# Shared-expert gate and up projections (step U) move from the score PSUM ring to the wide two-bank PSUM ring

A Trainium2 kernel in raw Bass, reviewed for correctness before it was run.

## The reference

~~~python
import numpy as np
import jax
import jax.numpy as jnp
def _softmax(x, axis=-1):
    return jax.nn.softmax(x, axis=axis)
def _gelu(x):
    return jax.nn.gelu(x, approximate=True)
def _silu(x):
    return jax.nn.silu(x)
def _sigmoid(x):
    return jax.nn.sigmoid(x)
def _layernorm(x, axis=-1, eps=1e-05):
    m = jnp.mean(x, axis=axis, keepdims=True)
    v = jnp.var(x, axis=axis, keepdims=True)
    return (x - m) / jnp.sqrt(v + eps)
def _scatter_add(tgt, idx, src, axis=0):
    return tgt.at[idx].add(src)
def _segment_sum(src, seg, n):
    return jax.ops.segment_sum(src, seg, n)
kernel_name = 'mk_sandwich_d1_jaxref_r8_130b8c'
def setup_inputs(seed: int=0):
    np.random.seed(seed)
    _w = jnp.asarray
    def _L0_attn_setup():
        import jax, jax.numpy as jnp
        import numpy as np
        import math
        B, T, C, NH = (4, 256, 128, 16)
        HS = C // NH
        def rope_cache(dim, max_pos):
            half = dim // 2
            inv_freq = 1.0 / 10000.0 ** (jnp.arange(half, dtype=jnp.float32) * 2.0 / dim)
            ang = jnp.arange(max_pos, dtype=jnp.float32)[:, None] * inv_freq[None, :]
            return (jnp.cos(ang), jnp.sin(ang))
        def apply_rope(x, cos, sin):
            x0 = x[..., 0::2]
            x1 = x[..., 1::2]
            c = cos[None, None, :, :]
            s = sin[None, None, :, :]
            r0 = x0 * c - x1 * s
            r1 = x0 * s + x1 * c
            return jnp.stack([r0, r1], axis=-1).reshape(x.shape)
        key = jax.random.key(seed)
        ks = jax.random.split(key, 5)
        sc = 1.0 / math.sqrt(C)
        return {'x': jax.random.normal(ks[0], (B, T, C), jnp.float32), 'Wq': jax.random.normal(ks[1], (C, C), jnp.float32) * sc, 'bq': jnp.zeros((C,), jnp.float32), 'Wk': jax.random.normal(ks[2], (C, C), jnp.float32) * sc, 'bk': jnp.zeros((C,), jnp.float32), 'Wv': jax.random.normal(ks[3], (C, C), jnp.float32) * sc, 'bv': jnp.zeros((C,), jnp.float32), 'Wp': jax.random.normal(ks[4], (C, C), jnp.float32) * sc, 'bp': jnp.zeros((C,), jnp.float32)}
    _L0_attn_in = _L0_attn_setup()
    def _L0_ffn_setup():
        import jax, jax.numpy as jnp
        import numpy as np
        DIM = 128
        INTER = 176
        N_EXPERTS = 16
        TOPK = 2
        N_SHARED = 2
        SHARED_INTER = N_SHARED * INTER
        ROUTE_SCALE = 1.0
        key = jax.random.key(seed)
        ks = jax.random.split(key, 16)
        s = 0.02
        return {'x': jax.random.normal(ks[0], (2, 256, DIM), dtype=jnp.float32), 'gate_w': jax.random.normal(ks[1], (DIM, N_EXPERTS), dtype=jnp.float32) * s, 'gate_b': jnp.zeros((N_EXPERTS,), dtype=jnp.float32), 'w1': jax.random.normal(ks[2], (N_EXPERTS, DIM, INTER), dtype=jnp.float32) * s, 'b1': jnp.zeros((N_EXPERTS, INTER), dtype=jnp.float32), 'w3': jax.random.normal(ks[3], (N_EXPERTS, DIM, INTER), dtype=jnp.float32) * s, 'b3': jnp.zeros((N_EXPERTS, INTER), dtype=jnp.float32), 'w2': jax.random.normal(ks[4], (N_EXPERTS, INTER, DIM), dtype=jnp.float32) * s, 'b2': jnp.zeros((N_EXPERTS, DIM), dtype=jnp.float32), 'sw1': jax.random.normal(ks[5], (DIM, SHARED_INTER), dtype=jnp.float32) * s, 'sb1': jax.random.normal(ks[6], (SHARED_INTER,), dtype=jnp.float32) * s, 'sw3': jax.random.normal(ks[7], (DIM, SHARED_INTER), dtype=jnp.float32) * s, 'sb3': jax.random.normal(ks[8], (SHARED_INTER,), dtype=jnp.float32) * s, 'sw2': jax.random.normal(ks[9], (SHARED_INTER, DIM), dtype=jnp.float32) * s, 'sb2': jax.random.normal(ks[10], (DIM,), dtype=jnp.float32) * s}
    _L0_ffn_in = _L0_ffn_setup()
    _d = {'L0_attn_x': _L0_attn_in['x'], 'L0_attn_Wq': _L0_attn_in['Wq'], 'L0_attn_bq': _L0_attn_in['bq'], 'L0_attn_Wk': _L0_attn_in['Wk'], 'L0_attn_bk': _L0_attn_in['bk'], 'L0_attn_Wv': _L0_attn_in['Wv'], 'L0_attn_bv': _L0_attn_in['bv'], 'L0_attn_Wp': _L0_attn_in['Wp'], 'L0_attn_bp': _L0_attn_in['bp'], 'L0_ffn_gate_w': _L0_ffn_in['gate_w'], 'L0_ffn_gate_b': _L0_ffn_in['gate_b'], 'L0_ffn_w1': _L0_ffn_in['w1'], 'L0_ffn_b1': _L0_ffn_in['b1'], 'L0_ffn_w3': _L0_ffn_in['w3'], 'L0_ffn_b3': _L0_ffn_in['b3'], 'L0_ffn_w2': _L0_ffn_in['w2'], 'L0_ffn_b2': _L0_ffn_in['b2'], 'L0_ffn_sw1': _L0_ffn_in['sw1'], 'L0_ffn_sb1': _L0_ffn_in['sb1'], 'L0_ffn_sw3': _L0_ffn_in['sw3'], 'L0_ffn_sb3': _L0_ffn_in['sb3'], 'L0_ffn_sw2': _L0_ffn_in['sw2'], 'L0_ffn_sb2': _L0_ffn_in['sb2']}
    _x0 = _d['L0_attn_x']
    _d['L0_attn_x'] = jax.random.normal(jax.random.fold_in(jax.random.key(seed), 1), (16, 512, 128), dtype=_x0.dtype)
    del _x0
    return _d
def reference(L0_attn_x, L0_attn_Wq, L0_attn_bq, L0_attn_Wk, L0_attn_bk, L0_attn_Wv, L0_attn_bv, L0_attn_Wp, L0_attn_bp, L0_ffn_gate_w, L0_ffn_gate_b, L0_ffn_w1, L0_ffn_b1, L0_ffn_w3, L0_ffn_b3, L0_ffn_w2, L0_ffn_b2, L0_ffn_sw1, L0_ffn_sb1, L0_ffn_sw3, L0_ffn_sb3, L0_ffn_sw2, L0_ffn_sb2):
    def _L0_attn_ref(x, Wq, bq, Wk, bk, Wv, bv, Wp, bp):
        import jax, jax.numpy as jnp
        import numpy as np
        import math
        B, T, C, NH = (4, 256, 128, 16)
        HS = C // NH
        def rope_cache(dim, max_pos):
            half = dim // 2
            inv_freq = 1.0 / 10000.0 ** (jnp.arange(half, dtype=jnp.float32) * 2.0 / dim)
            ang = jnp.arange(max_pos, dtype=jnp.float32)[:, None] * inv_freq[None, :]
            return (jnp.cos(ang), jnp.sin(ang))
        def apply_rope(x, cos, sin):
            x0 = x[..., 0::2]
            x1 = x[..., 1::2]
            c = cos[None, None, :, :]
            s = sin[None, None, :, :]
            r0 = x0 * c - x1 * s
            r1 = x0 * s + x1 * c
            return jnp.stack([r0, r1], axis=-1).reshape(x.shape)
        Bx, Tx, Cx = x.shape
        def split_heads(y):
            return y.reshape(Bx, Tx, NH, HS).transpose(0, 2, 1, 3)
        q = split_heads(x @ Wq + bq)
        k = split_heads(x @ Wk + bk)
        v = split_heads(x @ Wv + bv)
        cos, sin = rope_cache(HS, Tx)
        q = apply_rope(q, cos, sin)
        k = apply_rope(k, cos, sin)
        att = jnp.einsum('bhqd,bhkd->bhqk', q, k) * (1.0 / math.sqrt(HS))
        causal = jnp.tril(jnp.ones((Tx, Tx), bool))
        att = jnp.where(causal[None, None, :, :], att, jnp.float32(-10000000000.0))
        att = jax.nn.softmax(att, axis=-1)
        y = jnp.einsum('bhqk,bhkd->bhqd', att, v)
        y = y.transpose(0, 2, 1, 3).reshape(Bx, Tx, Cx)
        return y @ Wp + bp
    def _L0_ffn_ref(x, gate_w, gate_b, w1, b1, w3, b3, w2, b2, sw1, sb1, sw3, sb3, sw2, sb2):
        import jax, jax.numpy as jnp
        import numpy as np
        DIM = 128
        INTER = 176
        N_EXPERTS = 16
        TOPK = 2
        N_SHARED = 2
        SHARED_INTER = N_SHARED * INTER
        ROUTE_SCALE = 1.0
        shape = x.shape
        xf = x.reshape(-1, DIM)
        logits = xf @ gate_w + gate_b
        scores = jax.nn.softmax(logits.astype(jnp.float32), axis=-1)
        top_vals, top_idx = jax.lax.top_k(scores, TOPK)
        weights = (top_vals * ROUTE_SCALE).astype(x.dtype)
        cw = (jax.nn.one_hot(top_idx, N_EXPERTS, dtype=x.dtype) * weights[..., None]).sum(axis=1)
        h = jnp.einsum('td,edh->teh', xf, w1) + b1
        g = jnp.einsum('td,edh->teh', xf, w3) + b3
        a = jax.nn.silu(h) * g
        y = jnp.einsum('teh,ehd,te->td', a, w2, cw) + cw @ b2
        z = jax.nn.silu(xf @ sw1 + sb1) * (xf @ sw3 + sb3) @ sw2 + sb2
        return (y + z).reshape(shape)
    x = L0_attn_x
    x = x + _layernorm(_L0_attn_ref(_layernorm(x, axis=-1), L0_attn_Wq, L0_attn_bq, L0_attn_Wk, L0_attn_bk, L0_attn_Wv, L0_attn_bv, L0_attn_Wp, L0_attn_bp), axis=-1)
    x = x + _layernorm(_L0_ffn_ref(_layernorm(x, axis=-1), L0_ffn_gate_w, L0_ffn_gate_b, L0_ffn_w1, L0_ffn_b1, L0_ffn_w3, L0_ffn_b3, L0_ffn_w2, L0_ffn_b2, L0_ffn_sw1, L0_ffn_sb1, L0_ffn_sw3, L0_ffn_sb3, L0_ffn_sw2, L0_ffn_sb2), axis=-1)
    return x
_drawn_inputs = setup_inputs
def setup_inputs(seed=0):
    import zlib
    import numpy as np
    out = dict(_drawn_inputs(seed))
    spreads = {'L0_attn_bq': (0.0, 0.1),
     'L0_attn_bk': (0.0, 0.1),
     'L0_attn_bv': (0.0, 0.1),
     'L0_attn_bp': (0.0, 0.1),
     'L0_ffn_gate_b': (0.0, 0.1),
     'L0_ffn_b1': (0.0, 0.8),
     'L0_ffn_b3': (0.0, 0.8),
     'L0_ffn_b2': (0.0, 0.1)}
    factors = {'L0_ffn_w1': 2.796, 'L0_ffn_w3': 2.785, 'L0_ffn_sb1': 3.108, 'L0_ffn_sb3': 3.002}
    for name, (base, spread) in spreads.items():
        noise = np.random.default_rng([zlib.crc32(name.encode()), seed]).standard_normal(out[name].shape)
        drawn = base * np.exp(spread * noise) if base else spread * noise
        out[name] = jnp.asarray(drawn.astype(out[name].dtype))
    for name, factor in factors.items():
        out[name] = (out[name] * factor).astype(out[name].dtype)
    return out
~~~

## The kernel before

This version passed the check below.

Parts that the change does not touch are left out, as marked.

~~~python
from contextlib import ExitStack
import numpy as np
import concourse.bass as bass
from concourse import mybir
F32 = mybir.dt.float32
BF16 = mybir.dt.bfloat16
U32 = mybir.dt.uint32
I32 = mybir.dt.int32
ALU = mybir.AluOpType
ACT = mybir.ActivationFunctionType
AX = mybir.AxisListType
P = 128
NT = 4
NH, HS = 16, 8
HG = 4
NG = NH // HG
NPART = 3
ROWS = NPART * NPART * HS
SROWS = ROWS + NPART
TOPK = 2
ROW = P + 4
CAP = 72 * P
BG = 4
ROUND = 4
NEG = -1e30
EPS = 1e-5
def free_ap(ap, dims, offset=0):
    return bass.AP(ap.tensor, ap.offset + offset, [list(ap.ap[0])] + [list(d) for d in dims])
class Steps:
# ... lines 30 to 38 left out
    def closed(self):
        assert self.k == self.per, (self.k, self.per)
def wait(eng, sem, value):
    if isinstance(value, int) and value <= 0:
        return
    eng.wait_ge(sem, value)
P1_UNITS = [(3, (0, 1)), (3, (2, 3)), (2, (0, 1)), (2, (2, 3)), (1, (0, 1, 2, 3)), (0, (0, 1, 2, 3))]
P2_UNITS = ([(0, (h,)) for h in range(HG)] + [(1, (h,)) for h in range(HG)]
            + [(2, (0, 1)), (2, (2, 3))] + [(3, (0, 1, 2, 3))])
P1_N = len(P1_UNITS) * NG
P2_N = len(P2_UNITS)
LN_STEPS = 2 * NT
C_STEPS = LN_STEPS + 1
Z_STEPS = LN_STEPS + NT - 1
SLOTS = [
    "s0 last_v s1 X V last_heads s2 s3 late_p Q cos mask0 Y v0 s4 W s5 K s6 late_p sin0 s7 place sin1 late_p mask1 s8 "
    "s9 U0 mask2 mask3 late_p G0 H0 v1 s10 zstats zrstd M1 v2",
    "s0 s1 sin2 mask0 p s2 s3 p v3 d0 mask1 s4 s5 U1 sin3 p G1 s6 mask2 H1 v0 s7 mask3 Z p d1 s8 p s9 heads d2 stats s10 "
    "v1 v2",
    "s0 p p s1 U2 s2 p residual G2 s3 s4 p R mask0 H2 rstats s5 s6 v3 p p s7 s8 heads mask1 v0 s9 p p v1 rrstd s10 M0 "
    "p mask2 rnormal T d3 mask3 v2",
    "s0 s1 v3 p normal s2 s3 rX s4 p D rstd mask0 s5 p mask1 third0 s6 d4 third1 choose s7 v0 rL second p d5 mask2 s8 "
    "heads mask3 p s9 d6 p chosen rexp s10 d7 v1 v2",
]
LATE = " ".join(SLOTS).split().count("late_p")
OFFSET = dict(stats=4, rstd=4, normal=4, X=3, Q=3, cos=3, sin=3, R=3, T=3, second=3, third=3, V=1, p=1, late_p=0, M0=1, M1=0,
              s=0, v=0, mask=0, heads=0, last_v=-1, last_heads=-1, Y=-1, W=-1, zstats=-1, zrstd=-1, Z=-1, residual=-1,
              rstats=-1, rrstd=-1, rnormal=-1, rX=-1, rL=-1, choose=-1, rexp=-1, chosen=-1,
              K=-2, place=-2, U=-2, G=-2, H=-2, D=-2, d=-2)
FIRST, LAST = -4, 1
WIDE_STEPS = ("V", "X", "Q", "Y", "W", "T", "p", "rX", "rL")
MISC_STEPS = ("heads", "M", "K")
SCORE_STEPS = dict(s=1, U=2, D=1)
class Step:
    def __init__(self, what, offset, group, n):
        self.what, self.offset, self.group, self.n = what, offset, group, n
def schedule():
    steps, passed = [], 0
    for slot, text in enumerate(SLOTS):
        for word in text.split():
            what = word.rstrip("0123456789")
            offset = OFFSET[word] if word in OFFSET else OFFSET[what]
            n = int(word[len(what):] or 0)
            group = slot
            if what in ("last_v", "last_heads"):
                n, group, what = NT - 1, NG - 1, what[len("last_"):]
            elif word == "v3" or what == "heads":
                group = slot - 1
            elif what == "late_p":
                what, n, passed = "p", P1_N - LATE + passed, passed + 1
            elif what == "p":
                n, passed = passed - LATE, passed + 1
            steps.append(Step(what, offset, group, n))
    assert passed == P1_N
    return steps
class Ring:
    def __init__(self, B, uses, buffers):
        self.users, self.at, self.buffers = [], {}, buffers
        for i in range(FIRST, B + LAST + 1):
            for step in STEPS:
                for part in range(uses(step)):
                    if 0 <= i + step.offset < B:
                        self.at[i + step.offset, step, part] = len(self.users)
                        self.users.append((step, i + step.offset, part))
    def buffer(self, b, step, part=0):
        return self.at[b, step, part] % self.buffers
    def before(self, b, step, part=0):
        n = self.at[b, step, part] - self.buffers
        return self.users[n] if n >= 0 else None
STEPS = schedule()
GATE = next(s for s in STEPS if s.what == "rL")
def program(nc, x, Wq, bq, Wk, bk, Wv, bv, Wp, bp, gate_w, gate_b, w1, b1, w3, b3, w2, b2,
            sw1, sb1, sw3, sb3, sw2, sb2, cos, sin, out):
    B, T, C = x.shape
    E, _, INTER = w1.shape
    HALF = INTER // 2
    CH = [(c, min(P, sw1.shape[1] - c)) for c in range(0, sw1.shape[1], P)]
    NCH = len(CH)
    WIDE = 2 * INTER + P
    TS = B * NT * TOPK
    NBLK = -(-(TS + E) // BG) * BG
    NK = NT * TOPK
    SPARE = NBLK - TS
    WIDE_RING = Ring(B, lambda step: int(step.what in WIDE_STEPS), 2)
    SCORE_RING = Ring(B, lambda step: SCORE_STEPS.get(step.what, 0), 2)
    MISC_RING = Ring(B, lambda step: int(step.what in MISC_STEPS), 1)
    assert T == NT * P and C == P and B % 2 == 0
    SCALE = 1.0 / float(np.sqrt(HS))
    ctx = ExitStack()
    with ctx:
        def sb(name, shape, dt=F32):
            return ctx.enter_context(nc.sbuf_tensor(name, shape, dt))
        def sem(name):
            return ctx.enter_context(nc.semaphore(name))
        x1 = nc.dram_tensor("x1_scratch", [B, T, C], F32, kind="Internal").ap()
        shared_d = nc.dram_tensor("shared_scratch", [B, T, C], F32, kind="Internal").ap()
        sorted_d = nc.dram_tensor("sorted_scratch", [E * CAP + SPARE * P, ROW], F32, kind="Internal").ap()
        token_d = nc.dram_tensor("token_scratch", [(TS + 2 * 2 * SPARE) * P, C], F32, kind="Internal").ap()
        parts_d = [nc.dram_tensor(f"parts_scratch{n}", [2, NPART, P, T], BF16, kind="Internal").ap() for n in range(2)]
        wide = [ctx.enter_context(nc.psum_tensor(f"wide{n}", [P, 2, 512], F32)) for n in range(2)]
        score = [ctx.enter_context(nc.psum_tensor(f"score{n}", [P, 512], F32)) for n in range(2)]
        heads_ps = ctx.enter_context(nc.psum_tensor("heads_ps", [P, 512], F32))
        misc = ctx.enter_context(nc.psum_tensor("misc", [P, 512], F32))
# ... lines 142 to 181 left out
        VEXT = NT * NH * 32
# ... lines 183 to 246 left out
        N_SHUFFLE = 2 * NPART * 16
        N_W = 10 * 16
        x_v = x.rearrange("b (t p) c -> b p t c", p=P)
        x1_v = x1.rearrange("b (t p) c -> b p t c", p=P)
        shared_v = shared_d.rearrange("b (t p) c -> b p t c", p=P)
        out_v = out.rearrange("b (t p) c -> b p t c", p=P)
        row = lambda a: a.rearrange("(o n) -> o n", o=1)
        def iterations(eng, body):
            for i in range(FIRST, B + LAST + 1):
                body(i)
        def exists(i, offset):
            return 0 <= i + offset < B
        def wide_free(eng, b, step):
            read_by = dict(V=v_ready, X=xnT_ready, Q=qk_biased, Y=yT_ready, W=z_biased, T=rest_ready,
                           rX=r_xT_ready, rL=r_biased)
            last = WIDE_RING.before(b, step)
            if last is None:
                return
            user, c, _ = last
            if user.what == "p":
                eng.wait_ge(p1_max, c * P1_N + user.n + 1)
            else:
                eng.wait_ge(read_by[user.what], c + 1)
        def score_free(eng, b, step, part=0):
            last = SCORE_RING.before(b, step, part)
            if last is None:
                return
            user, c, which = last
            if user.what == "s":
                eng.wait_ge(exp_done, (c * NG + user.group) * P2_N + user.n + 1)
            elif user.what == "U" and which == 0:
                eng.wait_ge(s_tanh, c * NCH + user.n + 1)
            elif user.what == "U":
                eng.wait_ge(s_gate_biased, c * NCH + user.n + 1)
            else:
                eng.wait_ge(s_out_ready, c + 1)
        def misc_free(eng, b, step):
            last = MISC_RING.before(b, step)
            if last is None:
                return
            user, c, _ = last
            if user.what == "heads":
                eng.wait_ge(y_ready, c * NG + user.group + 1)
            elif user.what == "M":
                eng.wait_ge(m_ready[user.n], c + 1)
            else:
                eng.wait_ge(k_masked, c + 1)
        def apart(eng):
            eng.sem_inc(waits_passed, 1)
        def through(b, e, unit):
            return (unit // 2) * (b - e) + unit
        def until(b, e, unit):
            return (unit // 2) * (b - e)
        block = ctx.enter_context(nc.Block())
        w13_sb = view(qk4, F32, [E, 2 * INTER])
        w2_sb = view(front, F32, [E, 2, P])[0:HALF]
        sw1_sb = sb("sw1_sb", [P, sw1.shape[1]])
        sw3_sb = sb("sw3_sb", [P, sw1.shape[1]])
        sw2_sb = sb("sw2_sb", [P, NCH, P])
        sb1_col = sb("sb1_col", [P, NCH])
        sb1_half = sb("sb1_half", [P, NCH])
        sb3_col = sb("sb3_col", [P, NCH])
        gw_sb = sb("gw_sb", [P, E])
        gb_bc = sb("gb_bc", [P, E])
# ... lines 311 to 332 left out
        zr = [sb(f"zr{n}", [P, NT, ROW]) for n in range(2)]
        hT = sb("hT", [P, T])
        place_e = sb("place_e", [P, NK, E])
        place_f = sb("place_f", [P, NK])
# ... lines 337 to 351 left out
        s_th = [sb(f"s_th{n}", [P, T]) for n in range(2)]
        s_g = [sb(f"s_g{n}", [P, T]) for n in range(2)]
        s_out = sb("s_out", [P, NT, P])
        z_all = view(qk4, F32, [B, NT, P], NH * T)
# ... lines 356 to 367 left out
        NY = 4
# ... lines 369 to 451 left out
        N_FW = 16 * (6 + 2 * NCH)
        N_IDENT = 10
        GROUPS = NBLK // BG
        ROUNDS = GROUPS // ROUND
        assert GROUPS % ROUND == 0 and B == 2 * (ROUNDS - 1) and (E + 1) * CAP < 1 << 24 and B * T <= CAP - P
        token_v = token_d[0:TS * P, :].rearrange("(b t p k) c -> b p t (k c)", b=B, t=NT, p=P)
        def both(eng, sems, rounds, unit):
            for s in sems:
                eng.wait_ge(s, rounds // 2 * unit)
        def rounds(eng, body):
            for r in range(ROUNDS):
                for j in range(ROUND):
                    body(r, j, r == ROUNDS - 1 and j == ROUND - 1)
        @block.sync
        def _(sp):
# ... lines 467 to 538 left out
            for n, at in enumerate(tails):
                sp.dma_start(sorted_d[bass.ds(at, P), :], free_ap(blank[:], [[1, ROW]], n)).then_inc(tails_out, 16)
            sp.wait_ge(s_out_ready, B)
            apart(sp)
# ... lines 543 to 547 left out
            def block_in(r, j):
# ... lines 549 to 557 left out
                for k, at in enumerate(rows):
                    sp.dma_start(e_x[j][:, k, :], sorted_d[bass.ds(at, P), :]).then_inc(e_in[j], 16)
            for j in range(ROUND):
                block_in(0, j)
# ... lines 562 to 587 left out
        def _(pool):
# ... lines 589 to 592 left out
            nc.gpsimd.iota(blank[:], pattern=[[TOPK * P, 2 * SPARE + ROW]], base=(TS - TOPK * P) * P, channel_multiplier=TOPK,
                           allow_small_or_imprecise_dtypes=True).then_inc(ident_ready, 1)
            nc.gpsimd.iota(iota_row[:], pattern=[[P, NBLK]], base=0, channel_multiplier=0,
                           allow_small_or_imprecise_dtypes=True).then_inc(ident_ready, 1)
            nc.gpsimd.iota(region[:], pattern=[[CAP, E]], base=0, channel_multiplier=0,
                           allow_small_or_imprecise_dtypes=True).then_inc(ident_ready, 1)
            nc.gpsimd.affine_select(out=ident[:], in_=ident[:], compare_op=ALU.not_equal, fill=1.0, base=0,
                                    pattern=[[-1, P]], channel_multiplier=1).then_inc(ident_ready, 1)
# ... lines 601 to 604 left out
            nc.gpsimd.iota(iota_e[:], pattern=[[1, E]], base=0, channel_multiplier=0,
                           allow_small_or_imprecise_dtypes=True).then_inc(ident_ready, 1)
            nc.gpsimd.iota(iota_blk[:], pattern=[[1, NBLK]], base=0, channel_multiplier=0,
                           allow_small_or_imprecise_dtypes=True).then_inc(ident_ready, 1)
            nc.gpsimd.affine_select(out=before[:], in_=before[:], compare_op=ALU.is_gt, fill=0.0, base=0,
                                    pattern=[[1, P]], channel_multiplier=-1).then_inc(ident_ready, 1)
# ... lines 611 to 622 left out
            def body(i):
# ... lines 624 to 628 left out
                for step in STEPS:
# ... lines 630 to 639 left out
                    elif step.what == "rnormal":
# ... lines 641 to 643 left out
                        nc.gpsimd.iota(zr[e][:, :, P:P + 1].rearrange("p t c -> p (t c)"), pattern=[[TOPK * P, NT]],
                                       base=b * NT * TOPK * P, channel_multiplier=TOPK,
                                       allow_small_or_imprecise_dtypes=True).then_inc(row_numbered, 1)
                        pool.wait_ge(r_rstd, b + 1)
                        normalised(z, f_mv, f_rstd, zr[e][:, :, 0:P], r_centred, r_normalised, b)
                    elif step.what == "H":
                        f = (b * NCH + n) % 2
                        m = CH[n][1]
                        pool.wait_ge(s_silu, b * NCH + n + 1)
                        pool.wait_ge(s_gate_biased, b * NCH + n + 1)
                        if n == 0:
                            wait(pool, s_down, b)
                        nc.gpsimd.tensor_tensor(s_aT[n], s_h[f][0:m], s_g[f][0:m], ALU.mult).then_inc(s_gated, 1)
                    elif step.what == "d":
                        e = b % 2
# ... lines 659 to 743 left out
        def _(act):
# ... lines 745 to 750 left out
            for w, s in ((sw1_sb[:], sw1), (sw3_sb[:], sw3),
                         (sw2_sb[:, 0:NCH - 1, :], sw2[0:(NCH - 1) * P, :].rearrange("(c h) d -> h c d", h=P)),
                         (sw2_sb[0:CH[-1][1], NCH - 1, :], sw2[CH[-1][0]:, :]),
                         (gw_sb[:], gate_w), (gb_bc[:], row(gate_b).to_broadcast([P, E]))):
                act.dma_start(w, s).then_inc(f_fw, 16)
            for c, (at, m) in enumerate(CH):
                for col, v in ((sb1_col, sb1), (sb3_col, sb3)):
                    act.dma_start(col[0:m, c:c + 1], v[at:at + m].rearrange("(h o) -> h o", o=1)).then_inc(f_fw, 16)
            act.wait_ge(ident_ready, N_IDENT)
            act.dma_start(sorted_d[E * CAP:, :].rearrange("(n p) c -> p n c", p=P),
                          free_ap(blank[:], [[1, SPARE], [1, ROW]], SPARE)).then_inc(spare_filled, 16)
            def body(i):
# ... lines 763 to 777 left out
                for step in STEPS:
# ... lines 779 to 781 left out
                    e = b % 2
                    if step.what in WIDE_STEPS:
                        unit = wide[WIDE_RING.buffer(b, step)]
                    if step.what == "s":
                        kb, hs_ = P2_UNITS[n]
                        u = g * P2_N + n
                        N = T - kb * P
                        act.wait_ge(p2_scores, b * P2_N * NG + u + 1)
                        wait(act, pv_done, (b * NG + g - 1) * NT + kb + 1)
                        nc.scalar.activation(free_ap(prob[kb][:, hs_[0], :], [[1, N * len(hs_)]]),
                                             score[SCORE_RING.buffer(b, step)][:, 0:N * len(hs_)],
                                             ACT.Exp, scale=SCALE).then_inc(exp_done, 1)
                    elif step.what == "v" and n == NT - 1:
                        act.wait_ge(pv_done, (b * NG + g + 1) * NT)
                        wait(act, heads_transposed, b * NG + g)
                        nc.scalar.activation(oT[:], heads_ps[:], ACT.Copy).then_inc(heads_copied, 1)
                    elif step.what == "Y":
                        act.wait_ge(y_transposed, b + 1)
                        wait(act, projected, b)
                        nc.scalar.activation(yT[:], unit[:, 0, :], ACT.Copy).then_inc(yT_ready, 1)
                    elif step.what == "rX":
                        act.wait_ge(r_transposed, b + 1)
                        wait(act, s_gate_up, NCH * b)
                        wait(act, r_logits, b)
                        nc.scalar.activation(hT[:], unit[:, 0, :], ACT.Copy).then_inc(r_xT_ready, 1)
                    elif step.what == "U":
                        f, m = (b * NCH + n) % 2, CH[n][1]
                        act.wait_ge(s_up, b * NCH + n + 1)
                        if b == 0 and n == 0:
                            act.wait_ge(sb1_halved, NCH)
                        wait(act, s_gated, b * NCH + n - 1)
                        h = score[SCORE_RING.buffer(b, step, 0)][0:m, :]
                        nc.scalar.activation(s_h[f][0:m], h, ACT.Identity, bias=sb1_half[0:m, n:n + 1],
                                             scale=0.5).then_inc(s_halved, 1)
                        nc.scalar.activation(s_th[f][0:m], h, ACT.Tanh, bias=sb1_half[0:m, n:n + 1],
                                             scale=0.5).then_inc(s_tanh, 1)
                        act.wait_ge(s_gate_up, b * NCH + n + 1)
                        nc.scalar.activation(s_g[f][0:m], score[SCORE_RING.buffer(b, step, 1)][0:m, :], ACT.Identity,
                                             bias=sb3_col[0:m, n:n + 1]).then_inc(s_gate_biased, 1)
                    elif step.what == "D":
                        act.wait_ge(s_down, b + 1)
                        wait(act, s_stored, 16 * b)
                        nc.scalar.activation(s_out[:], score[SCORE_RING.buffer(b, step)][:].rearrange("p (t c) -> p t c", t=NT),
                                             ACT.Copy).then_inc(s_out_ready, 1)
                    elif step.what == "rexp":
                        act.wait_ge(r_shifted, b + 1)
                        nc.scalar.activation(ex[:], lg[:], ACT.Exp).then_inc(r_exp, 1)
                    elif step.what == "X":
                        act.wait_ge(x_transposed, b + 1)
                        wait(act, v_made, b - 1)
                        wait(act, qk_made, b)
                        nc.scalar.activation(xnT[e][:], unit[:, 0, :], ACT.Copy).then_inc(xnT_ready, 1)
                    elif step.what == "T":
                        act.wait_ge(qk_transposed, b + 1)
                        wait(act, parts_out, 16 * b)
                        nc.scalar.activation(parts[:, :, 0, :], unit[:], ACT.Copy).then_inc(part1_ready, 1)
                    elif step.what == "second":
                        act.wait_ge(rest_ready, b + 1)
                        nc.scalar.activation(parts[:, :, 1, :], rest[:], ACT.Copy).then_inc(part2_ready, 1)
            iterations(act, body)
            def x_back(n, k):
                act.wait_ge(e_transposed, n + 1)
                if not (isinstance(n, int) and n < 2):
                    act.wait_ge(e_up, n - 1)
                nc.scalar.activation(e_xT[k % 2][:], (heads_ps, misc)[k % 2][:, 0:P], ACT.Copy).then_inc(e_xT_ready, 1)
            def a_back(n, k):
                act.wait_ge(e_across, n + 1)
                if not (isinstance(n, int) and n < 2):
                    act.wait_ge(e_down, n - 1)
                nc.scalar.activation(e_aT[k % 2][:], score[k % 2][0:HALF, 0:2 * P].rearrange("p (a b) -> p a b", a=2),
                                     ACT.Copy).then_inc(e_aT_ready, 1)
            def experts(r, j, last):
                for k in range(BG):
                    n = (ROUND * r + j) * BG + k
                    if not (last and k == BG - 1):
                        x_back(n + 1, k + 1)
                    act.wait_ge(e_up, n + 1)
                    if not (isinstance(n, int) and n < 2):
                        act.wait_ge(e_silu, n - 1)
                    nc.scalar.activation(e_th[k % 2][:], wide[k % 2][:, 0, 0:INTER], ACT.Tanh, scale=0.5).then_inc(e_tanh, 1)
                    if not (isinstance(n, int) and n < 1):
                        a_back(n - 1, k + 1)
            x_back(0, 0)
            rounds(act, experts)
            a_back(NBLK - 1, 1)
            for b in range(B):
                act.wait_ge(c_shift, b + 1)
                for t in range(NT):
                    nc.scalar.activation(z_all[:, b, t, :], z_all[:, b, t, :], ACT.Identity, bias=c_nmr[b % 2][:, t:t + 1],
                                         scale=c_rstd[b % 2][:, t:t + 1]).then_inc(c_normal, 1)
        @block.vector
        def _(dve):
# ... lines 874 to 913 left out
            def over_tiles(ap, step, inner):
                return free_ap(ap, [[step, NT]] + inner)
            def shifted_logits(b, unit):
                dve.wait_ge(r_logits, b + 1)
                gs.round(b)
# ... lines 919 to 988 left out
            def body(i):
                if i == -2:
                    splits()
                for step in STEPS:
# ... lines 993 to 1007 left out
                    elif step.what == "G":
                        f, m = (b * NCH + n) % 2, CH[n][1]
                        dve.wait_ge(s_halved, b * NCH + n + 1)
                        dve.wait_ge(s_tanh, b * NCH + n + 1)
                        nc.vector.scalar_tensor_tensor(out=s_h[f][0:m], in0=s_th[f][0:m], scalar=1.0, in1=s_h[f][0:m],
                                                       op0=ALU.add, op1=ALU.mult).then_inc(s_silu, 1)
# ... lines 1014 to 1058 left out
                    elif step.what == "T":
                        dve.wait_ge(part1_ready, b + 1)
                        wait(dve, part3_ready, 2 * b)
                        nc.vector.tensor_tensor(rest[:], unit[:], parts[:, :, 0, :], ALU.subtract).then_inc(rest_ready, 1)
                    elif step.what == "p":
                        j, hs_ = P1_UNITS[n % len(P1_UNITS)]
# ... lines 1065 to 1067 left out
                        L = (j + 1) * P
# ... lines 1069 to 1088 left out
                    elif step.what == "W":
# ... lines 1090 to 1092 left out
                        wait(dve, r_centred, b)
                        nc.vector.tensor_tensor(z[:], unit[:, 0, :].rearrange("p (t c) -> p t c", t=NT),
                                                free_ap(bp_bc[:], [[0, NT], [1, P]]), ALU.add).then_inc(z_biased, 1)
                    elif step.what == "zstats":
# ... lines 1097 to 1112 left out
            def experts(r, j, last):
                for k in range(BG):
# ... lines 1115 to 1122 left out
                    dve.wait_ge(e_silu, n + 1)
                    if not (isinstance(n, int) and n < 2):
                        dve.wait_ge(e_across, n - 1)
                    nc.vector.scalar_tensor_tensor(out=e_a[k % 2][:], in0=e_s[k % 2][:], scalar=0.5,
# ... lines 1127 to 1130 left out
                    elif j >= 1:
                        expert_out(n - 2, k + BG - 2, r, j - 1)
                    elif not (isinstance(r, int) and r < 1):
                        expert_out(n - 2, k + BG - 2, r - 1, ROUND - 1)
            rounds(dve, experts)
# ... lines 1136 to 1151 left out
                nc.vector.tensor_scalar(c_vareps[b % 2][:], c_mv[b % 2][:].rearrange("p t s -> p (t s)")[:, 1:2 * NT:2], EPS, None,
                                        ALU.add).then_inc(c_varied, 1)
            def shift(b):
                dve.wait_ge(c_rooted, b + 1)
                if b >= 2:
                    dve.wait_ge(c_normal, NT * (b - 1))
                nc.vector.scalar_tensor_tensor(out=c_nmr[b % 2][:], in0=c_mv[b % 2][:].rearrange("p t s -> p (t s)")[:, 0:2 * NT:2],
                                               scalar=-1.0, in1=c_rstd[b % 2][:], op0=ALU.mult, op1=ALU.mult).then_inc(c_shift, 1)
            for b in range(B):
                combine(b)
                if b >= 1:
                    shift(b - 1)
            shift(B - 1)
        @block.tensor
        def _(pe):
            pe.wait_ge(weights_in, N_W)
            pe.wait_ge(ident_ready, N_IDENT)
            pe.wait_ge(filled, 4)
            def tables():
                pe.wait_ge(r_chosen, B)
                pe.wait_ge(heads_copied, B * NG)
                counts = chosen[B % 2][:, NK, :]
                nc.tensor.matmul(heads_ps[0:E, 0:1], counts, onesb[:, 0:1], start=True, stop=True)
                nc.tensor.matmul(wide[0][:, 0, 0:E], onesb[:], counts, start=True, stop=True).then_inc(p_total, 1)
                pe.wait_ge(p_blocks, 1)
                nc.tensor.matmul(wide[0][0:E, 1, 0:1], upto[:], nblk_b[:], start=True, stop=True).then_inc(p_ends, 1)
                pe.wait_ge(p_past, 1)
                nc.tensor.matmul(wide[1][:, 0, 0:NBLK], onesb[0:E, :], past[:], start=True, stop=True)
                nc.tensor.matmul(wide[1][:, 1, 0:NBLK], spare_b[:], past[:], start=True, stop=True).then_inc(p_experts, 1)
            def body(i):
                for step in STEPS:
                    if not exists(i, step.offset):
                        continue
                    b, g, n = i + step.offset, step.group, step.n
                    e = b % 2
                    if step.what in WIDE_STEPS:
                        unit = wide[WIDE_RING.buffer(b, step)]
                        wide_free(pe, b, step)
                    if step.what == "K":
                        pe.wait_ge(r_chosen, b + 1)
                        if b == 0:
                            pe.wait_ge(carry_cleared, 1)
                            pe.wait_ge(region_ready, 1)
                        misc_free(pe, b, step)
                        o = misc[:, 0:NK * E]
                        every = lambda ap, count: free_ap(ap, [[0, count], [1, E]])
                        nc.tensor.matmul(o, onesb[0:1, :], every(regionb[0:1, :], NK), start=True, stop=False)
                        nc.tensor.matmul(o, before[:], chosen[e][:, 0:NK, :].rearrange("p c e -> p (c e)"), start=False, stop=False)
                        for c in range(NK - 1):
                            nc.tensor.matmul(o[:, (c + 1) * E:], onesb[:], every(chosen[e][:, c, :], NK - 1 - c), start=False, stop=False)
                        nc.tensor.matmul(o, onesb[:], every(chosen[e][:, NK, :], NK), start=False, stop=True).then_inc(k_ranked, 1)
                    elif step.what == "U":
                        at, m = CH[n]
                        if n == 0:
                            pe.wait_ge(r_xT_ready, b + 1)
                            if b == 0:
                                pe.wait_ge(f_fw, N_FW)
                        for part, (w, done) in enumerate(((sw1_sb, s_up), (sw3_sb, s_gate_up))):
                            score_free(pe, b, step, part)
                            nc.tensor.matmul(score[SCORE_RING.buffer(b, step, part)][0:m, :], w[:, at:at + m], hT[:], start=True,
                                             stop=True).then_inc(done, 1)
                    elif step.what == "D":
                        if b == B - 1:
                            tables()
                        if b == 0:
                            pe.wait_ge(bias_kept, 16 * 2 * NPART)
                        score_free(pe, b, step)
                        pe.wait_ge(s_gated, NCH * (b + 1))
                        o = score[SCORE_RING.buffer(b, step)]
                        nc.tensor.matmul(o[:], onesb[0:NPART, :], free_ap(sb2_rows[:], [[0, NT], [1, P]]), start=True, stop=False)
                        for t in range(NT):
                            for c, (_, m) in enumerate(CH):
                                last = nc.tensor.matmul(o[:, t * P:(t + 1) * P], s_aT[c][:, t * P:(t + 1) * P], sw2_sb[0:m, c, :],
                                                        start=False, stop=(t == NT - 1 and c == NCH - 1))
                        last.then_inc(s_down, 1)
                    elif step.what == "s":
                        kb, hs_ = P2_UNITS[n]
                        u = g * P2_N + n
                        N = T - kb * P
                        if n == 0 and g % (NG // 2) == 0:
                            pe.wait_ge(m_in[g // (NG // 2)], 16 * NPART * (b + 1))
                        score_free(pe, b, step)
                        for k, h4 in enumerate(hs_):
                            h = g * HG + h4
                            last = nc.tensor.matmul(score[SCORE_RING.buffer(b, step)][:, k * N:(k + 1) * N],
                                                    k4[e][0:SROWS, h, kb * P:(kb + 1) * P], q4[e][0:SROWS, h, kb * P:T],
                                                    start=True, stop=True)
                        last.then_inc(p2_scores, 1)
                    elif step.what == "v":
# ... lines 1241 to 1262 left out
                    elif step.what == "p":
# ... lines 1264 to 1266 left out
                        L = (j + 1) * P
                        for k, h4 in enumerate(hs_):
                            h = n // len(P1_UNITS) * HG + h4
                            at = k * L
                            o = unit[:, k, 0:L] if j >= 2 else unit[:, at // 512, at % 512:at % 512 + L]
                            nc.tensor.matmul(o, q4[e][0:ROWS, h, j * P:(j + 1) * P], k4[e][0:ROWS, h, 0:L],
                                             start=True, stop=False)
                            last = nc.tensor.matmul(o[:, j * P:L], identb[:], maskneg[:], start=False, stop=True)
                        last.then_inc(p1_scores, 1)
                    elif step.what == "rX":
                        pe.wait_ge(r_normalised, b + 1)
                        for t in range(NT):
                            last = nc.tensor.transpose(unit[:, 0, t * P:(t + 1) * P], zr[e][:, t, 0:P], ident[:])
                        last.then_inc(r_transposed, 1)
                    elif step.what == "rL":
                        pe.wait_ge(r_xT_ready, b + 1)
                        if b == 0:
                            pe.wait_ge(f_fw, N_FW)
                        for t in range(NT):
                            last = nc.tensor.matmul(unit[:, 0, t * E:(t + 1) * E], hT[:, t * P:(t + 1) * P], gw_sb[:],
                                                    start=True, stop=True)
                        last.then_inc(r_logits, 1)
                    elif step.what == "X":
                        pe.wait_ge(xn_ready, b + 1)
                        for t in range(NT):
                            last = nc.tensor.transpose(unit[:, 0, t * P:(t + 1) * P], xn[:, t, :], ident[:])
                        last.then_inc(x_transposed, 1)
                    elif step.what == "V":
                        pe.wait_ge(xnT_ready, b + 1)
                        for t in range(NT):
                            last = nc.tensor.matmul(unit[:, 0, t * P:(t + 1) * P], xnT[e][:, t * P:(t + 1) * P],
                                                    wqkv[:, 2 * P:], start=True, stop=True)
                        last.then_inc(v_made, 1)
# ... lines 1300 to 1347 left out
            def down(n, k, expert):
# ... lines 1349 to 1352 left out
                for half in range(2):
                    nc.tensor.matmul(o, e_aT[k % 2][:, half, :], w2_sb[:, expert, half, :], start=(half == 0), stop=False)
                nc.tensor.matmul(o, onesb[0:NPART, :], bias_rows[:, expert, 2 * INTER:], start=False, stop=True).then_inc(e_down, 1)
            def experts(r, j, last, of, preload):
                g = ROUND * r + j
                for k in range(BG):
# ... lines 1359 to 1369 left out
                    nc.tensor.matmul(o, e_xT[k % 2][:], w13_sb[:, of[BG + k], :], start=True, stop=False)
                    nc.tensor.matmul(o, onesb[0:NPART, :], bias_rows[:, of[BG + k], 0:2 * INTER], start=False, stop=True).then_inc(e_up, 1)
                    if k == BG - 2 and preload:
                        following = experts_of(g + 1)
# ... lines 1374 to 1391 left out
NAMES = ["attn_x", "attn_Wq", "attn_bq", "attn_Wk", "attn_bk", "attn_Wv", "attn_bv", "attn_Wp", "attn_bp",
         "ffn_gate_w", "ffn_gate_b", "ffn_w1", "ffn_b1", "ffn_w3", "ffn_b3", "ffn_w2", "ffn_b2",
         "ffn_sw1", "ffn_sb1", "ffn_sw3", "ffn_sb3", "ffn_sw2", "ffn_sb2"]
def rope_tables(length, dim):
# ... lines 1396 to 1398 left out
    s = np.repeat(np.sin(ang), 2, axis=1) * np.tile(np.array([-1.0, 1.0], np.float32), dim // 2)
    lay = lambda a: np.ascontiguousarray(a.astype(np.float32).reshape(length // P, P, dim).transpose(1, 0, 2))
    return lay(c), lay(s)
def kernel(**inputs):
# ... lines 1403 to 1409 left out
    for name, a in arrays.items():
        args.append(nc.dram_tensor(name, a.shape, mybir.dt.from_np(a.dtype), kind="ExternalInput").ap())
    out = nc.dram_tensor("out", arrays["attn_x"].shape, F32, kind="ExternalOutput").ap()
# ... lines 1413 to 1416 left out
~~~

## The change

Each U step used to take two one-bank buffers from the score ring, which it shared with the attention scores and the shared expert's down projection. The change makes U an ordinary user of the wide ring: one two-bank unit per step, the up product in bank 0 and the gate product in bank 1. The score ring is then left to steps s and D, so U no longer interrupts the score and exponential pipeline. The wide ring's free test learns which semaphores show that U has been read, and the routing tables, which use the wide buffers directly at the end, wait for the last U reads.

~~~diff
--- before.py
+++ after.py
@@ -65,11 +65,11 @@
               s=0, v=0, mask=0, heads=0, last_v=-1, last_heads=-1, Y=-1, W=-1, zstats=-1, zrstd=-1, Z=-1, residual=-1,
               rstats=-1, rrstd=-1, rnormal=-1, rX=-1, rL=-1, choose=-1, rexp=-1, chosen=-1,
               K=-2, place=-2, U=-2, G=-2, H=-2, D=-2, d=-2)
 FIRST, LAST = -4, 1
-WIDE_STEPS = ("V", "X", "Q", "Y", "W", "T", "p", "rX", "rL")
+WIDE_STEPS = ("V", "X", "Q", "Y", "W", "T", "p", "rX", "rL", "U")
 MISC_STEPS = ("heads", "M", "K")
-SCORE_STEPS = dict(s=1, U=2, D=1)
+SCORE_STEPS = dict(s=1, D=1)
 class Step:
     def __init__(self, what, offset, group, n):
         self.what, self.offset, self.group, self.n = what, offset, group, n
 def schedule():
@@ -264,21 +264,20 @@
                 return
             user, c, _ = last
             if user.what == "p":
                 eng.wait_ge(p1_max, c * P1_N + user.n + 1)
+            elif user.what == "U":
+                eng.wait_ge(s_tanh, c * NCH + user.n + 1)
+                eng.wait_ge(s_gate_biased, c * NCH + user.n + 1)
             else:
                 eng.wait_ge(read_by[user.what], c + 1)
         def score_free(eng, b, step, part=0):
             last = SCORE_RING.before(b, step, part)
             if last is None:
                 return
-            user, c, which = last
+            user, c, _ = last
             if user.what == "s":
                 eng.wait_ge(exp_done, (c * NG + user.group) * P2_N + user.n + 1)
-            elif user.what == "U" and which == 0:
-                eng.wait_ge(s_tanh, c * NCH + user.n + 1)
-            elif user.what == "U":
-                eng.wait_ge(s_gate_biased, c * NCH + user.n + 1)
             else:
                 eng.wait_ge(s_out_ready, c + 1)
         def misc_free(eng, b, step):
             last = MISC_RING.before(b, step)
@@ -809,15 +808,15 @@
                         act.wait_ge(s_up, b * NCH + n + 1)
                         if b == 0 and n == 0:
                             act.wait_ge(sb1_halved, NCH)
                         wait(act, s_gated, b * NCH + n - 1)
-                        h = score[SCORE_RING.buffer(b, step, 0)][0:m, :]
+                        h = unit[0:m, 0, :]
                         nc.scalar.activation(s_h[f][0:m], h, ACT.Identity, bias=sb1_half[0:m, n:n + 1],
                                              scale=0.5).then_inc(s_halved, 1)
                         nc.scalar.activation(s_th[f][0:m], h, ACT.Tanh, bias=sb1_half[0:m, n:n + 1],
                                              scale=0.5).then_inc(s_tanh, 1)
                         act.wait_ge(s_gate_up, b * NCH + n + 1)
-                        nc.scalar.activation(s_g[f][0:m], score[SCORE_RING.buffer(b, step, 1)][0:m, :], ACT.Identity,
+                        nc.scalar.activation(s_g[f][0:m], unit[0:m, 1, :], ACT.Identity,
                                              bias=sb3_col[0:m, n:n + 1]).then_inc(s_gate_biased, 1)
                     elif step.what == "D":
                         act.wait_ge(s_down, b + 1)
                         wait(act, s_stored, 16 * b)
@@ -1169,8 +1168,10 @@
             pe.wait_ge(filled, 4)
             def tables():
                 pe.wait_ge(r_chosen, B)
                 pe.wait_ge(heads_copied, B * NG)
+                pe.wait_ge(s_tanh, NCH * B)
+                pe.wait_ge(s_gate_biased, NCH * B)
                 counts = chosen[B % 2][:, NK, :]
                 nc.tensor.matmul(heads_ps[0:E, 0:1], counts, onesb[:, 0:1], start=True, stop=True)
                 nc.tensor.matmul(wide[0][:, 0, 0:E], onesb[:], counts, start=True, stop=True).then_inc(p_total, 1)
                 pe.wait_ge(p_blocks, 1)
@@ -1206,10 +1207,9 @@
                             pe.wait_ge(r_xT_ready, b + 1)
                             if b == 0:
                                 pe.wait_ge(f_fw, N_FW)
                         for part, (w, done) in enumerate(((sw1_sb, s_up), (sw3_sb, s_gate_up))):
-                            score_free(pe, b, step, part)
-                            nc.tensor.matmul(score[SCORE_RING.buffer(b, step, part)][0:m, :], w[:, at:at + m], hT[:], start=True,
+                            nc.tensor.matmul(unit[0:m, part, :], w[:, at:at + m], hT[:], start=True,
                                              stop=True).then_inc(done, 1)
                     elif step.what == "D":
                         if b == B - 1:
                             tables()
~~~

## The check

The check is the build for the chip, then a run in the instruction-level simulator with its race detector on. The run must end, and the outputs must be finite and agree with the reference within bounds. The ways it can end:

A. it passes
B. a data race: two accesses to the same memory (SBUF, PSUM or DRAM) that nothing orders, a PSUM bank conflict among them
C. a semaphore race: a wait that different increments can meet, or an increment or clear that is not ordered with a wait and can change what the wait sees
D. deadlock or hang: instructions wait on each other for ever, whether the build finds the cycle, the simulator stops, or the run times out
E. NaN or inf turns up in an output or on the way
F. wrong values: finite, but they differ from the reference by more than the check allows
G. a read of memory that was never written or still holds another tile's data, or an access out of bounds
H. the build refuses the kernel: no space, an operand or instruction that the hardware rules do not allow, or a check of the builder such as low-precision accumulation
I. the chip stops the program with an error

## The review, before the run

**Shape and space.** `wide{n}` is `[P, 2, 512]` F32, so each part of a unit is exactly one 2 KiB bank. PSUM use stays at 4 wide + 2 score + heads + misc = 8 banks. CH is 128, 128, 96, and `unit[0:m, part, :]` is `[m, 512]`, matching `w[:, at:at + m]` against `hT`. Both matmuls use `start=True, stop=True`. ACT reads the same `0:m` rows, so no unwritten rows are read. Safe.

**Who selects the buffer.** Both PE and ACT set `unit = wide[WIDE_RING.buffer(b, step)]` when `step.what in WIDE_STEPS`, and U is now in that tuple. PE also calls `wide_free(pe, b, step)` there, before either matmul. One call covers both banks.

**Release of U's unit.** The readers are three ACT instructions: halved and tanh on bank 0, gate bias on bank 1. The next user waits for `s_tanh` and `s_gate_biased` at `c * NCH + user.n + 1`. Each semaphore rises once per U, in (b, n) order, from ACT alone, so the count names exactly that U. The halved read precedes the tanh on the same engine, as the old score ring already assumed. While PE writes bank 1, ACT may read bank 0; the banks differ.

**Acquisition by U.** The preceding users fall under `p1_max` or `read_by`, or, where an earlier U precedes, under the new U branch. A one-bank user between two two-bank users leaves no gap, since PE waited for the older one's readers before issuing it.

**Ring parity.** Wide users per batch go from 32 to 35, so in the full pipeline a step's buffer now alternates with b. All visible step code goes through `WIDE_RING.buffer`. Score users go from 51 to 45 per batch. The last D is index 815 before and 719 after, buffer 1 both times, so the expert phase meets the same final D buffer. The other buffer's last user is now an `s`. Its exponential feeds the probabilities that PE's v steps consume, so that read is over well before the expert phase.

**Score ring.** It keeps only s and D, and `score_free` handles both. No visible call still looks up U in it.

**Other buffers.** `hT` is still protected by `wait(act, s_gate_up, NCH * b)` and `r_logits`. `s_h`, `s_th` and `s_g` keep their `s_gated` waits.

**Deadlock in the steady state.** U0, U1 and U2 are in slots 0 to 2. Their ACT reads need `s_gated` of b*NCH-1, b*NCH and b*NCH+1, so U2 needs only H0 of the same batch; all are earlier steps. The wide user two places after U waits for an ACT read at an earlier position.

The DVE may block at `choose` until PE reaches `rL`. In the full pipeline `rL` reuses the unit of the `p` before D, whose maximum precedes `choose`. At i = B-1 and i = B, where no `p` lies between, `rL` reuses U2's unit. That read needs only H0 and G0, also earlier than `choose`. No cycle.

**Least trusted place: `tables()`.** It writes `wide[0]` and `wide[1]` outside the ring. At i = B+1 the only wide users are U0, U1 and U2 of batch B-1, all before D in PE order. Without new waits PE could overwrite the last U units before ACT reads them. `pe.wait_ge(s_tanh, NCH * B)` and its `s_gate_biased` twin close that. Earlier users are covered by their successors in the ring and by `r_chosen`.

The new waits make PE depend on ACT's U2, hence on Pool's H0 and the DVE's G0. A cycle would need the DVE to wait on `p_total` before G0. That DVE code is not shown, but PE's call sits at D, after all three G steps. A matching DVE place at D or after the loop is the natural reading.

**Numerics.** The arithmetic, dtypes and operands are unchanged.

Chances: A 87%, B 4%, C 1%, D 5%, E 0.5%, F 1%, G 0.5%, H 1%, I 0%.

Forecast: A

## The result

The version passed the check. It also gave the right result on a Trainium2 chip.

## An earlier try

An earlier version of this change failed with a data race:

~~~text
PsumBankConflict: PSUM bank conflict (core 0): Activation READ(wide0) and the earlier PE WRITE(wide0) both use PSUM bank 0, partitions 0-31, and nothing orders them: the earlier instruction is PE instruction #5413 and engine Activation is only synchronized with PE instructions through #5408. Two engines may not access one 2048-byte PSUM bank within the same 32-partition quadrant at the same time, reads included and whether or not their bytes overlap (here partitions 0-127 on PE and 0-127 on Activation): the bank is one single-ported RAM per partition and the hardware does not arbitrate. On trn2 the NEFF runs to completion and NRT reports TRAINIUM_NC_ERROR_TYPE_PSUM_COLLISION (NRT_EXEC_COMPLETED_WITH_ERR, code 1004), a colliding read can return corrupted data and a colliding Activation or DVE write is mostly dropped; measured for every pairing of a PE write, an Activation read or write and a DVE read or write in one block, clean across quadrants and across banks. Order the two with a semaphore wait, or put them on different banks. (neuron-cc's scheduler fences such pairs, in a pass concourse does not run; Tile serializes the accesses to each PSUM bank.)
[cut]
~~~

From that version to this one:

~~~diff
--- before.py
+++ after.py
@@ -1163,18 +1163,20 @@
             shift(B - 1)
         @block.tensor
         def _(pe):
             pe.wait_ge(weights_in, N_W)
             pe.wait_ge(ident_ready, N_IDENT)
             pe.wait_ge(filled, 4)
             def tables():
                 pe.wait_ge(r_chosen, B)
                 pe.wait_ge(heads_copied, B * NG)
+                pe.wait_ge(s_tanh, NCH * B)
+                pe.wait_ge(s_gate_biased, NCH * B)
                 counts = chosen[B % 2][:, NK, :]
                 nc.tensor.matmul(heads_ps[0:E, 0:1], counts, onesb[:, 0:1], start=True, stop=True)
                 nc.tensor.matmul(wide[0][:, 0, 0:E], onesb[:], counts, start=True, stop=True).then_inc(p_total, 1)
                 pe.wait_ge(p_blocks, 1)
                 nc.tensor.matmul(wide[0][0:E, 1, 0:1], upto[:], nblk_b[:], start=True, stop=True).then_inc(p_ends, 1)
                 pe.wait_ge(p_past, 1)
                 nc.tensor.matmul(wide[1][:, 0, 0:NBLK], onesb[0:E, :], past[:], start=True, stop=True)
                 nc.tensor.matmul(wide[1][:, 1, 0:NBLK], spare_b[:], past[:], start=True, stop=True).then_inc(p_experts, 1)
             def body(i):
~~~

## Which parts matter

Each of these was run through the same check:

- the change without its part at lines 274 to 280 (from `user, c, which = last`) of the kernel before: passed the check

## Why

**The end of the ring: `tables()`.** This is the place the runs decide. `tables()` writes `wide[0]` and `wide[1]` directly, without `wide_free`. The wide ring now has 35 users per batch (24 `p`, eight single steps and three U), so 560 in all, numbered 0 to 559.

The last three are U0, U1 and U2 of batch 15 at numbers 557, 558 and 559, in buffers 1, 0 and 1. They run at i = 17, and no wide user follows them. U2's own `wide_free` waits only for U0. U1 in `wide[0]` and U2 in `wide[1]` have no successor.

PE's own program supplies no earlier order. In step D, `tables()` is called before `pe.wait_ge(s_gated, NCH * (b + 1))`, the wait that would imply through Pool's H that U had been read. `r_chosen` and `heads_copied` belong to steps that say nothing about these U reads.

The earlier try lacked the two added waits and failed there. If each matmul takes one PE number and waits take none, the report counts out. #5413 is the matmul into `wide[0][:, 0, 0:E]` and #5412 the one into `heads_ps`. #5411 and #5410 are U2, #5409 is U1's gate and #5408 U1's up product. Activation knew PE only through #5408, which is what its `s_up` wait for U1 gives, so PE could write bank 0 ahead of U1's reads.

The version that passed differs only by `pe.wait_ge(s_tanh, NCH * B)` and `pe.wait_ge(s_gate_biased, NCH * B)`. Each counts 48 increments, the last by U2 of batch 15, so both buffers are covered. Which of the two waits is needed alone was not run.

**Release inside the ring.** A U unit holds two banks read by three Activation instructions. `wide_free` waits for `s_tanh` at `c * NCH + user.n + 1`, after both bank 0 reads, and for `s_gate_biased` at the same count, after the bank 1 read. Both rise once per U, from Activation alone, so the count names one U. By the code, waiting for `s_tanh` alone would let a later two-bank user write bank 1 while the gate product is still to be read; not run. Without the new branch, `read_by[user.what]` has no entry for U and the build would stop; not run.

**Banks within one unit.** PE writes `unit[0:m, 1, :]` while Activation may already read `unit[0:m, 0, :]`. Each part is 512 F32 values, one whole bank, so the two engines are in different banks.

**Deadlock.** `tables()` stands in PE's D, after U0 to U2. The new waits need Activation's U2, which needs `s_gated` at 46, that is Pool's H0 of batch 15. H0 needs the DVE's G0, Activation's U0 and `s_down` at 15. All of these precede D in step order. The DVE code that answers `p_total` is left out above; the pass shows that no cycle arises.

**The score ring.** `SCORE_STEPS` has no U, so `SCORE_RING` holds only s and D and the old U branches in `score_free` can never be taken. The run that kept them passed, as expected of dead code. It says nothing about the other parts.

## On a chip

Little is left open here: this version also gave the right result on a Trainium2 chip. The Trainium skill's page "PSUM — Partial Sum Buffer" says that reads near the edge of a collision can go wrong even without the error being raised, so one right run alone would not prove the order; that rests on the waits in the code and the race detector's pass.

## The review in hindsight

The forecast was right, and the deciding step was the paragraph on `tables()`. It noticed that `tables()` writes the wide buffers outside the ring and that at i = B+1 "the only wide users are U0, U1 and U2 of batch B-1". It concluded that "Without new waits PE could overwrite the last U units before ACT reads them." The earlier try failed on exactly that, and the two waits are its whole repair.

One statement under "Ring parity" was wrong, though the run passed all the same: the other score buffer's last user is not an `s`. Step s ends at i = 15, so number 718 is D of batch 14, at i = 16, and its reader is Activation's copy into `s_out`.

One link was left unsaid. D already waits on `s_gated` at `NCH * (b + 1)`, which would imply the U reads, but that line follows the `tables()` call. Naming this order would have shown from the code why the `s_gated` wait does not make the explicit waits redundant.

The remaining doubt, a cycle through the DVE's wait on `p_total`, turned on lines that are left out, and the review said so.

## What to carry to other kernels

When a new kind of step joins a buffer ring, look for code that uses the same buffers without going through the ring, above all after the last trip. The ring protects a user only through its successor, so check which wait before such code shows that the last user of each buffer has been read. Check that the wait stands before the first write: one that follows a few lines later does not order that write. For a unit of several PSUM banks, check that the waits cover every reader of every bank.
